# Restructured start of the SP load queue: the last two item-feature loads and the first adjacency loads into the slots they share

A Trainium2 kernel in raw Bass, reviewed for correctness before it was run.

## The reference

~~~python
import numpy as np
import jax
import jax.numpy as jnp
def _softmax(x, axis=-1):
    return jax.nn.softmax(x, axis=axis)
def _gelu(x):
    return jax.nn.gelu(x, approximate=True)
def _silu(x):
    return jax.nn.silu(x)
def _sigmoid(x):
    return jax.nn.sigmoid(x)
def _layernorm(x, axis=-1, eps=1e-05):
    m = jnp.mean(x, axis=axis, keepdims=True)
    v = jnp.var(x, axis=axis, keepdims=True)
    return (x - m) / jnp.sqrt(v + eps)
def _scatter_add(tgt, idx, src, axis=0):
    return tgt.at[idx].add(src)
def _segment_sum(src, seg, n):
    return jax.ops.segment_sum(src, seg, n)
kernel_name = 'mk_adj_preln_d2_adj_r2_d45499'
def setup_inputs(seed: int=0):
    np.random.seed(seed)
    _w = jnp.asarray
    def _rec_inputs():
        import jax
        import jax.numpy as jnp
        _gk = jax.random.key(seed)
        x = -8.776e-05 + 1 * jax.random.normal(jax.random.fold_in(_gk, 1), (10000, 128), jnp.float32)
        _a = jax.random.bernoulli(jax.random.fold_in(_gk, 2), 0.0016, (10000, 10000))
        _a = jnp.logical_or(_a, jnp.eye(10000, dtype=bool))
        _af = _a.astype(jnp.float32)
        _af = _af * jax.random.uniform(jax.random.fold_in(_gk, 3), (10000, 10000), jnp.float32, 0.05, 1)
        adj = _af
        return (x, adj)
    x, adj = _rec_inputs()
    def _L0_gnn_setup():
        import jax, jax.numpy as jnp
        import numpy as np
        N_USER = 10000
        N_ITEM = 10000
        HID = 128
        key = jax.random.key(seed)
        k1, k2, k3, k4, k5, k6, k7 = jax.random.split(key, 7)
        scale = 1.0 / np.sqrt(HID)
        return {'user_feat': jax.random.normal(k1, (N_USER, HID), dtype=jnp.float32), 'item_feat': jax.random.normal(k2, (N_ITEM, HID), dtype=jnp.float32), 'adj': jax.random.uniform(k3, (N_USER, N_ITEM), dtype=jnp.float32), 'W_item': jax.random.uniform(k4, (HID, HID), dtype=jnp.float32, minval=-scale, maxval=scale), 'b_item': jax.random.uniform(k5, (HID,), dtype=jnp.float32, minval=-scale, maxval=scale), 'W_user': jax.random.uniform(k6, (HID, HID), dtype=jnp.float32, minval=-scale, maxval=scale), 'b_user': jax.random.uniform(k7, (HID,), dtype=jnp.float32, minval=-scale, maxval=scale)}
    _L0_gnn_all = _L0_gnn_setup()
    _L0_gnn_in = {k: v for k, v in _L0_gnn_all.items() if k in ('item_feat', 'W_item', 'b_item', 'W_user', 'b_user')}
    del _L0_gnn_all
    def _L1_gnn_setup():
        import jax, jax.numpy as jnp
        import numpy as np
        key = jax.random.key(seed)
        k1, k2, k3, k4 = jax.random.split(key, 4)
        N, F_in, F_out = (4096, 128, 128)
        x = jax.random.normal(k1, (N, F_in), dtype=jnp.float32)
        adj = jax.random.uniform(k2, (N, N), dtype=jnp.float32)
        lim = 1.0 / np.sqrt(F_in)
        W = jax.random.uniform(k3, (F_out, F_in), dtype=jnp.float32, minval=-lim, maxval=lim)
        b = jax.random.uniform(k4, (F_out,), dtype=jnp.float32, minval=-lim, maxval=lim)
        return {'x': x, 'adj': adj, 'W': W, 'b': b}
    _L1_gnn_all = _L1_gnn_setup()
    _L1_gnn_in = {k: v for k, v in _L1_gnn_all.items() if k in ('W', 'b')}
    del _L1_gnn_all
    return {'x': x, 'adj': adj, 'L0_gnn_item_feat': _L0_gnn_in['item_feat'], 'L0_gnn_W_item': _L0_gnn_in['W_item'], 'L0_gnn_b_item': _L0_gnn_in['b_item'], 'L0_gnn_W_user': _L0_gnn_in['W_user'], 'L0_gnn_b_user': _L0_gnn_in['b_user'], 'L1_gnn_W': _L1_gnn_in['W'], 'L1_gnn_b': _L1_gnn_in['b']}
def reference(x, adj, L0_gnn_item_feat, L0_gnn_W_item, L0_gnn_b_item, L0_gnn_W_user, L0_gnn_b_user, L1_gnn_W, L1_gnn_b):
    import jax
    import jax.numpy as jnp
    def _L0_gnn_ref(user_feat, item_feat, adj, W_item, b_item, W_user, b_user):
        import jax, jax.numpy as jnp
        import numpy as np
        N_USER = 10000
        N_ITEM = 10000
        HID = 128
        h = item_feat @ W_item.T + b_item
        b = user_feat @ W_user.T + b_user
        return jax.nn.relu(adj @ h + b)
    def _L1_gnn_ref(x, adj, W, b):
        import jax, jax.numpy as jnp
        import numpy as np
        N = adj.shape[0]
        adj = adj + jnp.eye(N, dtype=adj.dtype)
        deg = adj.sum(axis=1)
        deg_inv_sqrt = deg ** (-0.5)
        deg_inv_sqrt = jnp.where(jnp.isinf(deg_inv_sqrt), 0.0, deg_inv_sqrt)
        adj_normalized = deg_inv_sqrt[:, None] * adj * deg_inv_sqrt[None, :]
        support = x @ W.T + b
        return adj_normalized @ support
    h = jnp.maximum(_layernorm(x, axis=-1), 0.0)
    x = x + _L0_gnn_ref(h, L0_gnn_item_feat, adj, L0_gnn_W_item, L0_gnn_b_item, L0_gnn_W_user, L0_gnn_b_user)
    h = jnp.maximum(_layernorm(x, axis=-1), 0.0)
    x = x + _L1_gnn_ref(h, adj, L1_gnn_W, L1_gnn_b)
    return x
_drawn_inputs = setup_inputs
def setup_inputs(seed=0):
    import zlib
    import numpy as np
    out = dict(_drawn_inputs(seed))
    spreads = {}
    factors = {}
    for name, (base, spread) in spreads.items():
        noise = np.random.default_rng([zlib.crc32(name.encode()), seed]).standard_normal(out[name].shape)
        drawn = base * np.exp(spread * noise) if base else spread * noise
        out[name] = jnp.asarray(drawn.astype(out[name].dtype))
    for name, factor in factors.items():
        out[name] = (out[name] * factor).astype(out[name].dtype)
    return out
~~~

## The kernel before

This version passed the check below.

Parts that the change does not touch are left out, as marked.

~~~python
import concourse.bass as bass
from concourse import mybir
from contextlib import ExitStack
F32 = mybir.dt.float32
F32R = mybir.dt.float32r
ALU = mybir.AluOpType
ACT = mybir.ActivationFunctionType
N = 10000
F = 128
ROWS = 125
CHUNKS = 4
BLOCK = ROWS * CHUNKS
BLOCKS = N // BLOCK
GROUP = CHUNKS * BLOCK
SECTION = 4
SECTIONS = BLOCKS // SECTION
SLOTS = 4
PER_SLOT = BLOCKS // SLOTS
PARTED = 12
WHOLE = BLOCKS - PARTED
HELD = [6, 8, PARTED, PARTED, PARTED]
FRESH = [(), (), (), (12, 13, 14, 16), (12, 13, 14, 16)]
SPLITS = [held + len(fresh) for held, fresh in zip(HELD, FRESH)]
LATER = range(min(HELD), PARTED)
SCRATCH = 1024
HALF = GROUP // 2
RING = 4
LN_EPS = 1e-5
def done(n):
    return n + 1
def stored(n):
    return 16 * (n + 1)
def loaded(n):
    return 16 * n
def wait_alone(eng, semaphore, value, passed):
    eng.wait_ge(semaphore, value)
    eng.sem_inc(passed, 1)
def is_split(g, section):
    return g < HELD[section] or g in FRESH[section]
def fresh_before(b, section):
    per_block = [sum(2 if g < SECTION * q else 1 for g in fresh) for q, fresh in enumerate(FRESH)]
    return SECTION * sum(per_block[:section]) + per_block[section] * (b - SECTION * section)
def halves_until(b, section):
    return 2 * (SECTION * sum(SPLITS[:section]) + SPLITS[section] * (b - SECTION * section))
def natives_until(b, section):
    return (SECTION * (BLOCKS * section - sum(SPLITS[:section]))
            + (BLOCKS - SPLITS[section]) * (b - SECTION * section))
def tensor_lead(g, section):
    layers = 2 if g < SECTION * section else 1
    return layers * (3 if is_split(g, section) else 4) * CHUNKS - (20 if is_split(g, section) else 12)
def column_blocks(section):
    known = SECTION * section
    last = [known - 1] if section else []
    natives = [g for g in range(known, BLOCKS) if not is_split(g, section)]
    out = natives[:3]
    left = [g for g in range(BLOCKS) if g not in out + last]
    n, lead = len(left), 0
    share = sum(tensor_lead(g, section) for g in left) / n
    for i in range(n):
        turn = (i + 2) * len(FRESH[section]) // n > sum(g in FRESH[section] for g in out)
        choice = [g for g in left if (g in FRESH[section]) == turn]
        best = min(choice or left, key=lambda g: (abs(lead + tensor_lead(g, section) - share * (i + 1)), g))
        left.remove(best)
        lead += tensor_lead(best, section)
        out.append(best)
    return out + last
def second_split(v, g):
    return v > 0
def second_blocks(v):
    return list(range(BLOCKS - SECTION * (v + 1), BLOCKS))
def splits_in(v):
    return sum(second_split(v, g) for g in second_blocks(v))
def halves_before(t, v):
    return (halves_until(BLOCKS, SECTIONS - 1)
            + 2 * (SECTION * sum(splits_in(u) for u in range(v)) + splits_in(v) * (t - SECTION * v)))
def natives_before(t, v):
    natives = [SECTION * (u + 1) - splits_in(u) for u in range(v + 1)]
    return natives_until(BLOCKS, SECTIONS - 1) + SECTION * sum(natives[:v]) + natives[v] * (t - SECTION * v)
def loads_before(section_index):
    return PER_SLOT * BLOCKS + SECTION * section_index * (section_index + 1) // 2
def gnn_two_layers(nc, x, adj_t, item_t, w_item_t, b_item4, w_user_t, b_user, w_out_t, b_out4, out):
    ctx = ExitStack()
    with ctx:
        def sb(name, shape, dt=F32):
            return ctx.enter_context(nc.sbuf_tensor(name, shape, dt))
        def bank(name):
            return ctx.enter_context(nc.psum_tensor(name, [128, 512], F32))
        def sem(name):
            return ctx.enter_context(nc.semaphore(name))
        x1_dram = nc.dram_tensor("x1_dram", (BLOCKS, ROWS, CHUNKS * F), F32, kind="Internal").ap()
        part_dram = nc.dram_tensor("part_dram", (BLOCKS, F, BLOCK), F32, kind="Internal").ap()
        h_high = sb("h_high", [ROWS, PARTED * CHUNKS * F], F32R)
        h_low = sb("h_low", [ROWS, PARTED * CHUNKS * F], F32R)
        h_whole = sb("h_whole", [ROWS, WHOLE * CHUNKS * F])
        s_high = sb("s_high", [ROWS, PARTED * CHUNKS * F], F32R)
        s_low = sb("s_low", [ROWS, PARTED * CHUNKS * F], F32R)
        s_whole = sb("s_whole", [ROWS, WHOLE * CHUNKS * F])
        adj_high = [sb(f"adj_high{i}", [ROWS, HALF], F32R) for i in range(RING)]
        adj_low = [sb(f"adj_low{i}", [ROWS, HALF], F32R) for i in range(RING)]
        d_sb = sb("d_sb", [ROWS, BLOCKS * CHUNKS])
        adj_sb = [sb(f"adj{i}", [128, GROUP]) for i in range(SLOTS)]
        acc = sb("acc", [128, GROUP])
        fresh_high = [sb(f"fresh_high{i}", [ROWS, CHUNKS * F], F32R) for i in range(2)]
        fresh_low = [sb(f"fresh_low{i}", [ROWS, CHUNKS * F], F32R) for i in range(2)]
        ident = sb("ident", [128, 128])
        ones_col = sb("ones_col", [128, 1])
        minus_half = sb("minus_half", [ROWS, CHUNKS])
        wu = sb("wu", [F, F])
        wo = sb("wo", [F, F])
        bu = sb("bu", [F, 1])
        bo_all = sb("bo_all", [ROWS, CHUNKS * F])
        x_in = sb("x_in", [ROWS, CHUNKS, F])
        normed = sb("normed", [ROWS, CHUNKS, F])
        x1 = sb("x1", [ROWS, CHUNKS, F])
        turned = sb("turned", [F, BLOCK])
        r_t = sb("r_t", [F, BLOCK])
        part = sb("part", [F, BLOCK])
        fold = turned
        w_item = fold[:, 0:F]
        ones_row = fold[0:1, F:2 * F]
        items = [adj_sb[2], adj_sb[3], acc, adj_sb[2], adj_sb[3]]
        bi_all = x1[:, :, :].rearrange("p c f -> p (c f)")
        h_tmp = [normed[:, :, :].rearrange("p c f -> p (c f)"), x_in[:, :, :].rearrange("p c f -> p (c f)")]
        b_item_row, b_out_row = h_tmp[0][0:1, :], h_tmp[1][0:1, :]
        stats = {k: sb(f"stats_{k}", [ROWS, CHUNKS, 6]) for k in "u2"}
        shift = {k: sb(f"shift_{k}", [ROWS, CHUNKS]) for k in "u2"}
        mv = {k: sb(f"mv_{k}", [ROWS, CHUNKS, 2]) for k in "u2"}
        var = {k: sb(f"var_{k}", [ROWS, CHUNKS]) for k in "u2"}
        rstd = {k: sb(f"rstd_{k}", [ROWS, CHUNKS]) for k in "u2"}
        deg0 = sb("deg0", [ROWS, CHUNKS])
        deg1 = sb("deg1", [ROWS, CHUNKS])
        dpow = sb("dpow", [ROWS, CHUNKS])
        dcur = sb("dcur", [ROWS, CHUNKS])
        z1, z2, ps_u, ps_r, ps_h, ps_s, ps_d = (bank(n) for n in ("z1", "z2", "ps_u", "ps_r", "ps_h", "ps_s", "ps_d"))
        z_banks = [z1, z2]
        h_banks = [ps_s, ps_r, z1, z2]
        consts_in = sem("consts_in")
        consts_set = sem("consts_set")
        w_item_in = sem("w_item_in")
        bias_rows_in = sem("bias_rows_in")
        ident_zero = sem("ident_zero")
        item_in = [sem(f"item_in{i}") for i in range(len(items))]
        bias_mm = sem("bias_mm")
        bias_done = sem("bias_done")
        h_mm = sem("h_mm")
        adj_in = [sem(f"adj_in{i}") for i in range(SLOTS)]
        highs_made = sem("highs_made")
        lows_made = sem("lows_made")
        fresh_highs = sem("fresh_highs")
        fresh_lows = sem("fresh_lows")
        halves_used = sem("halves_used")
        natives_used = sem("natives_used")
        row_sums = sem("row_sums")
        waits_passed = sem("waits_passed")
        STAGES = ("u_stats", "u_aggr", "u_var", "u_rstd", "u_shift", "u_norm", "u_turned", "u_relu", "u_added",
                  "z1_summed", "r_relu", "r_turned", "x1_made", "l2_stats", "l2_aggr", "l2_var", "l2_rstd", "l2_shift",
                  "h2_norm", "h2_turned", "h2_relu", "sup_mm", "sup_bias", "s_scaled", "s_high", "s_made",
                  "fold_half", "fold_made", "deg_mm", "deg_zero", "deg_safe", "deg_pow", "d_cur", "d_made",
                  "part_made", "zt_made", "zt_turned", "out_made")
        STAGES_DMA = ("xu_in", "xr_in", "x1_stored", "part_stored", "part_in", "x1_in", "out_stored")
        S = {n: sem(n) for n in STAGES + STAGES_DMA}
        part_zero = sem("part_zero")
        h_sum = sem("h_sum")
        h_high_made = sem("h_high_made")
        h_low_made = sem("h_low_made")
        held_high = sem("held_high")
        held_low = sem("held_low")
        block = ctx.enter_context(nc.Block())
        def first_pass(eng, body):
            cuts = sorted({0, 1, PARTED, PARTED + 1} | {SECTION * q for q in range(1, SECTIONS + 1)})
            for lo, hi in zip(cuts[:-1], cuts[1:]):
                if hi - lo == 1:
                    body(lo, lo // SECTION, lo == 0)
                else:
                    with eng.Fori(lo, hi) as b:
                        body(b, lo // SECTION, False)
        def before_is_parted(b, section):
            return b <= PARTED if isinstance(b, int) else section < PARTED // SECTION
        def fresh_features(g, section):
            if g not in FRESH[section]:
                return []
            return [(0, h_whole, g - PARTED)] + ([(1, s_whole, g - PARTED)] if g < SECTION * section else [])
        def later_whole(g):
            return WHOLE - len(LATER) + g - LATER[0]
        def second_pass(eng, body):
            for t in range(SECTION):
                body(t, 0, t == 0, t % 2)
            for v in range(1, SECTIONS):
                with eng.Fori(SECTION * v, SECTION * (v + 1) - 1, 2) as t:
                    body(t, v, False, 0)
                    body(t + 1, v, False, 1)
        def whole_block(features, i):
            return features[:, i * CHUNKS * F:(i + 1) * CHUNKS * F]
        def h_of(i):
            return whole_block(s_whole, later_whole(i)) if i in LATER else h_tmp[i % 2]
        def second_loads(t, v, p):
            return loads_before(v) + (v + 1) * (t - SECTION * v) + p // SLOTS
        @block.sync
        def _(sp):
            sp.dma_start(w_item, w_item_t).then_inc(w_item_in, 16)
            for i in range(3):
                sp.dma_start(items[i][:, :], item_t[i]).then_inc(item_in[i], 16)
            for dst, src in ((wu[:, :], w_user_t), (wo[:, :], w_out_t), (bu[:, :], b_user)):
                sp.dma_start(dst, src).then_inc(consts_in, 16)
            after_items = []
            def natives_up_to(section, p):
                return sum(not is_split(g, section) for g in column_blocks(section)[:p + 1])
            def pass1(b, section, first):
                for p, g in enumerate(column_blocks(section)):
                    if not (first and p < SLOTS):
                        wait_alone(sp, row_sums, BLOCKS * b + p - SLOTS + 1, waits_passed)
                        if p >= SLOTS:
                            natives = natives_until(b, section) + natives_up_to(section, p - SLOTS)
                        else:
                            natives = natives_until(b, section) - min(
                                BLOCKS - SPLITS[q] - natives_up_to(q, BLOCKS - SLOTS + p)
                                for q in (max(section - 1, 0), section))
                        if not first or natives > 0:
                            wait_alone(sp, natives_used, natives, waits_passed)
                    if first and p in (2, 3):
                        sp.wait_ge(h_mm, SLOTS * (p - 1))
                        sp.dma_start(items[p + 1][:, :], item_t[p + 1]).then_inc(item_in[p + 1], 16)
                        after_items.append((p, g))
                        if p == 3:
                            for q, h in after_items:
                                sp.wait_ge(h_mm, SLOTS * (q + 2))
                                sp.dma_start(adj_sb[q][:, :], adj_t[b, h]).then_inc(adj_in[q], 16)
                        continue
                    sp.dma_start(adj_sb[p % SLOTS][:, :], adj_t[b, g]).then_inc(adj_in[p % SLOTS], 16)
            def pass2(t, v, first, half):
                order = second_blocks(v)
                for p, g in enumerate(order):
                    if first:
                        sp.wait_ge(row_sums, BLOCKS * BLOCKS - SLOTS + 1 + p)
                        sp.wait_ge(natives_used, natives_until(BLOCKS - 1, SECTIONS - 1)
                                   + natives_up_to(SECTIONS - 1, BLOCKS - SLOTS + p))
                    elif v == 0:
                        sp.wait_ge(natives_used, natives_before(t - 1, v) + p + 1)
                    else:
                        if p < SLOTS:
                            natives = natives_before(t, v) - (SLOTS - 1 - p)
                            halves = halves_before(t, v) - 2 * (SLOTS - 1 - p)
                        else:
                            natives = natives_before(t, v) + sum(not second_split(v, q) for q in order[:p - SLOTS + 1])
                            halves = halves_before(t, v) + 2 * sum(second_split(v, q) for q in order[:p - SLOTS + 1])
                        wait_alone(sp, natives_used, natives, waits_passed)
                        wait_alone(sp, lows_made, halves, waits_passed)
                    sp.dma_start(adj_sb[p % SLOTS][:, :], adj_t[BLOCKS - 1 - t, g]).then_inc(adj_in[p % SLOTS], 16)
            first_pass(sp, pass1)
            second_pass(sp, pass2)
        @block.gpsimd
        def _(pool):
            for name in ("u_rstd", "l2_rstd", "deg_pow"):
                pool.sem_inc(S[name], 1)
            pool.memset(ident[:, :], 0.0).then_inc(ident_zero, 1)
            pool.memset(ones_col[:, :], 1.0).then_inc(consts_set, 1)
            pool.memset(ones_row, 1.0).then_inc(consts_set, 1)
            pool.memset(minus_half[:, :], -0.5).then_inc(consts_set, 1)
            pool.wait_ge(ident_zero, 1)
            pool.affine_select(out=ident[:, :], in_=ident[:, :], compare_op=ALU.not_equal, fill=1.0, base=0,
                               pattern=[[-1, 128]], channel_multiplier=1).then_inc(consts_set, 1)
            pool.wait_ge(consts_set, 4)
            def power(dst, src, wait_on, signal, k):
                pool.wait_ge(S[wait_on], done(k + 1))
                pool.tensor_tensor(dst[:, :], src[:, :], minus_half[:, :], ALU.pow).then_inc(S[signal], 1)
            def load_x(dst, src, signal):
                pool.dma_start(dst[:, :, :].rearrange("p c f -> p (c f)"), src).then_inc(S[signal], 16)
            def end_of_block(e):
                load_x(x_in, x[e], "xr_in")
                power(dpow, deg1, "deg_safe", "deg_pow", e)
                power(rstd["2"], var["2"], "l2_var", "l2_rstd", e)
            def pass1(b, section, first):
                if first:
                    pool.wait_ge(h_high_made, PARTED)
                    pool.wait_ge(h_low_made, PARTED)
                else:
                    wait_alone(pool, S["u_norm"], done(b), waits_passed)
                    wait_alone(pool, S["x1_made"], done(b - 1), waits_passed)
                load_x(x_in, x[b], "xu_in")
                power(rstd["u"], var["u"], "u_var", "u_rstd", b)
                if not first:
                    wait_alone(pool, S["u_norm"], done(b + 1), waits_passed)
                    end_of_block(b - 1)
            def pass2(t, v, first, half):
                if first:
                    wait_alone(pool, S["x1_made"], done(BLOCKS - 1), waits_passed)
                    end_of_block(BLOCKS - 1)
                    pool.wait_ge(S["x1_stored"], stored(BLOCKS))
                    pool.wait_ge(S["part_stored"], loaded(BLOCKS))
                wait_alone(pool, S["zt_made"], done(t), waits_passed)
                pool.dma_start(part[:, :], part_dram[BLOCKS - 1 - t]).then_inc(S["part_in"], 16)
                wait_alone(pool, S["out_made"], done(t), waits_passed)
                load_x(x1, x1_dram[BLOCKS - 1 - t], "x1_in")
            first_pass(pool, pass1)
            second_pass(pool, pass2)
        @block.scalar
        def _(act):
            for dst, src in ((b_item_row, b_item4), (b_out_row, b_out4)):
                act.dma_start(dst, src).then_inc(bias_rows_in, 16)
            for name in ("u_relu", "r_relu", "h2_relu", "part_made", "u_norm", "h2_norm", "s_scaled", "s_high"):
                act.sem_inc(S[name], 1)
            for name in ("x1_stored", "out_stored"):
                act.sem_inc(S[name], 16)
            act.wait_ge(part_zero, 1)
            for b in range(SECTION):
                act.dma_start(part_dram[b], part[:, :]).then_inc(S["part_stored"], 16)
            act.wait_ge(consts_in, 48)
            for i in range(PARTED):
                act.wait_ge(h_sum, i + 1)
                act.activation(whole_block(h_high, i), h_of(i), ACT.Copy).then_inc(h_high_made, 1)
            def apply_norm(src, key, prefix, k, signal):
                act.wait_ge(S[prefix + "_shift"], done(k + 1))
                for c in range(CHUNKS):
                    last = act.activation(normed[:, c, :], src[:, c, :], ACT.Identity, bias=shift[key][:, c:c + 1],
                                          scale=rstd[key][:, c:c + 1])
                last.then_inc(S[signal], 1)
            def scale_s(e, split):
                act.wait_ge(S["sup_bias"], done(e + 1))
                for c in range(CHUNKS):
                    last = act.activation(normed[:, c, :], normed[:, c, :], ACT.Copy, scale=dcur[:, c:c + 1])
                last.then_inc(S["s_scaled"], 1)
                act.wait_ge(S["s_scaled"], done(e + 1))
                to = s_high[:, bass.ts(e, CHUNKS * F)] if split else s_whole[:, bass.ts(e - PARTED, CHUNKS * F)]
                act.activation(to, normed[:, :, :].rearrange("p c f -> p (c f)"), ACT.Copy).then_inc(S["s_high"], 1)
            def round_half(m, ring, p, half):
                if not isinstance(m, int) or m >= RING:
                    act.wait_ge(halves_used, m - RING + 1)
                act.activation(adj_high[ring % RING][:, :], adj_sb[p % SLOTS][0:ROWS, half * HALF:(half + 1) * HALF],
                               ACT.Copy).then_inc(highs_made, 1)
            def store_x1(e):
                act.wait_ge(S["s_made"], done(e + 1))
                act.dma_start(x1_dram[e], x1[:, :, :].rearrange("p c f -> p (c f)")).then_inc(S["x1_stored"], 16)
            def relu_h2(e):
                act.wait_ge(S["h2_turned"], done(e + 1))
                act.activation(turned[:, :], ps_h[:, 0:BLOCK], ACT.Relu).then_inc(S["h2_relu"], 1)
            def pass1(b, section, first):
                n = 0
                fresh_used = 0
                for p, g in enumerate(column_blocks(section)):
                    if p == 4:
                        if not first:
                            act.wait_ge(S["s_made"], done(b - 1))
                        apply_norm(x_in, "u", "u", b, "u_norm")
                    if p == 8:
                        act.wait_ge(S["u_turned"], done(b + 1))
                        if not first:
                            act.wait_ge(S["sup_mm"], done(b - 1))
                        act.activation(turned[:, :], ps_u[:, 0:BLOCK], ACT.Relu).then_inc(S["u_relu"], 1)
                    if p == 10 and not first:
                        apply_norm(x1, "2", "l2", b - 1, "h2_norm")
                    if p == 13 and not first:
                        act.wait_ge(S["u_added"], done(b + 1))
                        relu_h2(b - 1)
                    if p == 17 and not first:
                        scale_s(b - 1, before_is_parted(b, section))
                    if p == BLOCKS - 1 and not first:
                        store_x1(b - 1)
                    for layer, features, i in fresh_features(g, section):
                        act.wait_ge(halves_used, halves_until(b, section) + fresh_used)
                        act.activation(fresh_high[layer][:, :], whole_block(features, i), ACT.Copy).then_inc(
                            fresh_highs, 1)
                    if is_split(g, section):
                        if g in FRESH[section]:
                            fresh_used = n + 2
                        act.wait_ge(adj_in[p % SLOTS], 16 * (PER_SLOT * b + p // SLOTS + 1))
                        for half in range(2):
                            round_half(halves_until(b, section) + n, n, p, half)
                            n += 1
                if section:
                    act.wait_ge(S["z1_summed"], done(b - SECTION + 1))
                else:
                    act.wait_ge(halves_used, halves_until(b + 1, section))
                    act.wait_ge(natives_used, natives_until(b + 1, section))
                act.wait_ge(S["r_turned"], done(b))
                act.activation(r_t[:, :], z1[:, 0:BLOCK], ACT.Relu, bias=bu[:, 0:1]).then_inc(S["r_relu"], 1)
                if section:
                    act.wait_ge(halves_used, halves_until(b + 1, section))
                    act.wait_ge(natives_used, natives_until(b + 1, section))
                    act.wait_ge(S["part_stored"], loaded(b))
                    act.activation(part[:, :], z2[:, 0:BLOCK], ACT.Copy).then_inc(S["part_made"], 1)
                    act.wait_ge(S["part_made"], done(b - SECTION + 1))
                    act.dma_start(part_dram[b], part[:, :]).then_inc(S["part_stored"], 16)
            def store_out(t):
                act.wait_ge(S["out_made"], done(t + 1))
                act.dma_start(out[BLOCKS - 1 - t], normed[:, :, :].rearrange("p c f -> p (c f)")).then_inc(
                    S["out_stored"], 16)
            def pass2(t, v, first, half):
                if first:
                    apply_norm(x1, "2", "l2", BLOCKS - 1, "h2_norm")
                    relu_h2(BLOCKS - 1)
                    scale_s(BLOCKS - 1, False)
                    store_x1(BLOCKS - 1)
                    act.wait_ge(halves_used, halves_until(BLOCKS, SECTIONS - 1))
                    for g in range(WHOLE):
                        act.activation(whole_block(h_high, g), whole_block(s_whole, g), ACT.Copy).then_inc(held_high, 1)
                n = 0
                for p, g in enumerate(second_blocks(v)):
                    if p == (9 if v > 1 else 7 if v else 3) and not first:
                        store_out(t - 1)
                    if second_split(v, g):
                        act.wait_ge(adj_in[p % SLOTS], 16 * (second_loads(t, v, p) + 1))
                        for h in range(2):
                            round_half(halves_before(t, v) + n, n, p, h)
                            n += 1
            first_pass(act, pass1)
            second_pass(act, pass2)
            store_out(BLOCKS - 1)
            act.wait_ge(S["out_stored"], stored(BLOCKS))
        @block.vector
        def _(dve):
            for name in ("u_stats", "u_aggr", "u_var", "u_shift", "x1_made", "l2_stats", "l2_aggr", "l2_var",
                         "l2_shift", "sup_bias", "s_made", "fold_half",
                         "fold_made", "deg_zero", "deg_safe", "d_cur", "d_made", "zt_made", "out_made"):
                dve.sem_inc(S[name], 1)
            dve.memset(part[:, :], 0.0).then_inc(part_zero, 1)
            dve.wait_ge(bias_mm, 2)
            dve.tensor_copy(bi_all, ps_u[0:ROWS, :]).then_inc(bias_done, 1)
            dve.tensor_copy(bo_all[:, :], ps_h[0:ROWS, :]).then_inc(bias_done, 1)
            dve.wait_ge(bias_done, 2)
            for i in range(BLOCKS):
                to = h_of(i) if i < PARTED else whole_block(h_whole, i - PARTED)
                if 2 <= i < PARTED:
                    dve.wait_ge(h_low_made, i - 1)
                dve.wait_ge(h_mm, i + 1)
                dve.tensor_tensor(to, h_banks[i % 4][0:ROWS, :], bi_all, ALU.add).then_inc(h_sum, 1)
                j = i - 1
# ... lines 427 to 481 left out
            def take_low(m, ring, p, half):
                if not isinstance(m, int) or m >= RING:
                    dve.wait_ge(halves_used, m - RING + 1)
                dve.wait_ge(highs_made, m + 1)
                dve.tensor_tensor(adj_low[ring % RING][:, :], adj_sb[p % SLOTS][0:ROWS, half * HALF:(half + 1) * HALF],
                                  adj_high[ring % RING][:, :].bitcast(F32), ALU.subtract).then_inc(lows_made, 1)
            def pass1(b, section, first):
                n = 0
                fresh = 0
                for p, g in enumerate(column_blocks(section)):
# ... lines 492 to 514 left out
                    if is_split(g, section):
                        for half in range(2):
                            take_low(halves_until(b, section) + n, n, p, half)
                            n += 1
                    dve.wait_ge(adj_in[p % SLOTS], 16 * (PER_SLOT * b + p // SLOTS + 1))
                    if p == 1:
                        if not first:
                            dve.wait_ge(S["fold_made"], done(b))
                        dve.tensor_tensor(acc[0:ROWS, :], adj_sb[0][0:ROWS, :], adj_sb[1][0:ROWS, :], ALU.add).then_inc(
                            row_sums, 2)
                    if p > 1:
                        dve.wait_ge(row_sums, BLOCKS * b + p)
                        dve.tensor_tensor(acc[0:ROWS, :], acc[0:ROWS, :], adj_sb[p % SLOTS][0:ROWS, :],
                                          ALU.add).then_inc(row_sums, 1)
                dve.wait_ge(row_sums, BLOCKS * (b + 1))
# ... lines 530 to 554 left out
            def pass2(t, v, first, half):
# ... lines 556 to 567 left out
                for p, g in enumerate(second_blocks(v)):
                    if p == (2 if v else 0) and not first:
                        take_sum(t, v, 1 - half)
                    if p == (7 if v else 1) and not first:
                        finish(t - 1)
                    if second_split(v, g):
# ... lines 574 to 581 left out
        def _(pe):
# ... lines 583 to 590 left out
            for i in range(BLOCKS):
                ps = h_banks[i % 4]
                if i % CHUNKS == 0:
                    pe.wait_ge(item_in[i // CHUNKS], 16)
                if i >= 4:
                    pe.wait_ge(h_sum, i - 3)
                for c in range(CHUNKS):
                    at = (i % CHUNKS * CHUNKS + c) * ROWS
                    last = pe.matmul(ps[0:ROWS, c * F:(c + 1) * F], items[i // CHUNKS][:, at:at + ROWS], w_item,
                                     start=True, stop=True)
                last.then_inc(h_mm, 1)
            pe.wait_ge(consts_in, 48)
            pe.wait_ge(h_low_made, PARTED)
# ... lines 604 to 607 left out
            def native_products(z, features, i, p, starts, ends):
                for c in range(CHUNKS):
                    last = pe.matmul(z[:, 0:BLOCK], tile(features, i, c),
                                     adj_sb[p % SLOTS][0:ROWS, c * BLOCK:(c + 1) * BLOCK],
                                     start=starts and c == 0, stop=ends and c == CHUNKS - 1)
                return last
            def split_products(z, high, low, i, ring, half, starts, ends):
                a_high, a_low = adj_high[ring % RING], adj_low[ring % RING]
                for j in range(CHUNKS // 2):
                    c = half * CHUNKS // 2 + j
                    at = slice(j * BLOCK, (j + 1) * BLOCK)
                    pe.matmul(z[:, 0:BLOCK], tile(high, i, c), a_high[:, at], start=starts and c == 0, stop=False)
                    pe.matmul(z[:, 0:BLOCK], tile(low, i, c), a_high[:, at], start=False, stop=False)
                    last = pe.matmul(z[:, 0:BLOCK], tile(high, i, c), a_low[:, at], start=False,
                                     stop=ends and c == CHUNKS - 1)
                return last
            def turn_rows(ps, src, signal):
# ... lines 625 to 653 left out
            def pass1(b, section, first):
# ... lines 655 to 661 left out
                for p, g in enumerate(order):
                    ends = p == BLOCKS - 1
                    pe.wait_ge(adj_in[p % SLOTS], 16 * (PER_SLOT * b + p // SLOTS + 1))
                    if p in both[:1]:
                        pe.wait_ge(S["part_made"], done(b - SECTION))
                        pe.wait_ge(S["s_made"], done(known - 1))
                    if ends and section:
                        pe.wait_ge(S["s_made"], done(known))
                    if is_split(g, section):
# ... lines 671 to 676 left out
                        for half in range(2):
                            pe.wait_ge(lows_made, halves_until(b, section) + n + 1)
                            last = split_products(z1, *by_layer[0], n, half, p == 0, ends)
                            if ends and half and section:
                                last.then_inc(S["z1_summed"], 1)
                            if g < known:
# ... lines 683 to 685 left out
                    else:
                        h, i = (s_whole, later_whole(g)) if g in LATER else (h_whole, g - PARTED)
                        last = native_products(z1, h, i, p, p == 0, ends)
                        if ends and section:
                            last.then_inc(S["z1_summed"], 1)
                        if g < known:
# ... lines 692 to 710 left out
            def pass2(t, v, first, half):
                order = second_blocks(v)
                z = z_banks[half]
                if first:
                    degree_sums(BLOCKS - 1)
                    pe.wait_ge(S["r_relu"], done(BLOCKS))
                    pe.wait_ge(S["part_made"], done(BLOCKS - SECTION))
                elif not (v == 0 and t < 2):
                    pe.wait_ge(S["zt_made"], done(t - 1))
                if v == 1:
                    pe.wait_ge(held_low, WHOLE)
                n = 0
                for p, g in enumerate(order):
                    starts, ends = p == 0, p == len(order) - 1
                    pe.wait_ge(adj_in[p % SLOTS], 16 * (second_loads(t, v, p) + 1))
                    if first and ends:
                        support(BLOCKS - 1)
                        pe.wait_ge(S["s_made"], done(BLOCKS))
# ... lines 729 to 734 left out
                    else:
                        native_products(z, s_whole, g - PARTED, p, starts, ends).then_inc(natives_used, 1)
                    if first and p == 0:
                        turn_r(BLOCKS - 1)
                    if first and p == 1:
                        turn_h2(BLOCKS - 1)
                    if not first and p == min(3, SECTION * (v + 1) - 3):
                        turn_sum(t - 1)
            def turn_sum(t):
# ... lines 744 to 749 left out
def build(nc, shapes):
    def dram(name, shape, kind="ExternalInput"):
        return nc.dram_tensor(name, shape, F32, kind=kind).ap()
# ... lines 753 to 755 left out
def kernel(x, adj, L0_gnn_item_feat, L0_gnn_W_item, L0_gnn_b_item, L0_gnn_W_user, L0_gnn_b_user, L1_gnn_W, L1_gnn_b):
# ... lines 757 to 762 left out
    adj = np.asarray(adj)
    adj_t = np.zeros((BLOCKS, BLOCKS, 128, CHUNKS, BLOCK), adj.dtype)
    adj_t[:, :, :ROWS] = adj.reshape(BLOCKS, BLOCK, BLOCKS, CHUNKS, ROWS).transpose(0, 2, 4, 3, 1)
    arrays = {
        "in_x": by_chunks(np.asarray(x)),
        "in_adj_t": adj_t.reshape(BLOCKS, BLOCKS, 128, GROUP),
        "in_item_t": np.ascontiguousarray(np.asarray(L0_gnn_item_feat).reshape(
            SECTIONS, GROUP, F).transpose(0, 2, 1)),
        "in_w_item_t": np.ascontiguousarray(np.asarray(L0_gnn_W_item).T),
        "in_b_item": np.tile(np.asarray(L0_gnn_b_item), CHUNKS).reshape(1, CHUNKS * F),
# ... lines 773 to 775 left out
        "in_b_out": np.tile(np.asarray(L1_gnn_b), CHUNKS).reshape(1, CHUNKS * F),
    }
    nc = bacc.Bacc("TRN2", target_bir_lowering=False, num_devices=1, dynamic_dma_scratch_size=SCRATCH)
    build(nc, [(n, a.shape) for n, a in arrays.items()])
    r = run_bass_kernel_spmd(nc, [arrays], core_ids=[0])
    got = r.results[0]["out_0_dram"]
    return got.reshape(BLOCKS, ROWS, CHUNKS, F).transpose(0, 2, 1, 3).reshape(N, F)
~~~

## The change

At the start of the first pass, `adj_sb[2]` and `adj_sb[3]` carry item-feature groups before they carry adjacency blocks. The change drops the deferred list `after_items` and the `continue`. It issues both remaining item loads together at `p == 2`, and lets slots 2 and 3 reach the ordinary adjacency load behind one extra wait on `h_mm`. Thresholds are now written with `CHUNKS`, since they count blocks of an item group rather than ring slots.

~~~diff
--- before.py
+++ after.py
@@ -201,9 +201,8 @@
             for i in range(3):
                 sp.dma_start(items[i][:, :], item_t[i]).then_inc(item_in[i], 16)
             for dst, src in ((wu[:, :], w_user_t), (wo[:, :], w_out_t), (bu[:, :], b_user)):
                 sp.dma_start(dst, src).then_inc(consts_in, 16)
-            after_items = []
             def natives_up_to(section, p):
                 return sum(not is_split(g, section) for g in column_blocks(section)[:p + 1])
             def pass1(b, section, first):
                 for p, g in enumerate(column_blocks(section)):
@@ -216,17 +215,14 @@
                                 BLOCKS - SPLITS[q] - natives_up_to(q, BLOCKS - SLOTS + p)
                                 for q in (max(section - 1, 0), section))
                         if not first or natives > 0:
                             wait_alone(sp, natives_used, natives, waits_passed)
+                    if first and p == 2:
+                        for q in (2, 3):
+                            sp.wait_ge(h_mm, CHUNKS * (q - 1))
+                            sp.dma_start(items[q + 1][:, :], item_t[q + 1]).then_inc(item_in[q + 1], 16)
                     if first and p in (2, 3):
-                        sp.wait_ge(h_mm, SLOTS * (p - 1))
-                        sp.dma_start(items[p + 1][:, :], item_t[p + 1]).then_inc(item_in[p + 1], 16)
-                        after_items.append((p, g))
-                        if p == 3:
-                            for q, h in after_items:
-                                sp.wait_ge(h_mm, SLOTS * (q + 2))
-                                sp.dma_start(adj_sb[q][:, :], adj_t[b, h]).then_inc(adj_in[q], 16)
-                        continue
+                        sp.wait_ge(h_mm, CHUNKS * (p + 2))
                     sp.dma_start(adj_sb[p % SLOTS][:, :], adj_t[b, g]).then_inc(adj_in[p % SLOTS], 16)
             def pass2(t, v, first, half):
                 order = second_blocks(v)
                 for p, g in enumerate(order):
~~~

## The check

The check is the build for the chip, then a run in the instruction-level simulator with its race detector on. The run must end, and the outputs must be finite and agree with the reference within bounds. The ways it can end:

A. it passes
B. a data race: two accesses to the same memory (SBUF, PSUM or DRAM) that nothing orders, a PSUM bank conflict among them
C. a semaphore race: a wait that different increments can meet, or an increment or clear that is not ordered with a wait and can change what the wait sees
D. deadlock or hang: instructions wait on each other for ever, whether the build finds the cycle, the simulator stops, or the run times out
E. NaN or inf turns up in an output or on the way
F. wrong values: finite, but they differ from the reference by more than the check allows
G. a read of memory that was never written or still holds another tile's data, or an access out of bounds
H. the build refuses the kernel: no space, an operand or instruction that the hardware rules do not allow, or a check of the builder such as low-precision accumulation
I. the chip stops the program with an error

## The review, before the run

The edit is confined to the SP queue, and only to the trip with `first` true. `first_pass` passes `lo == 0`, so that is the unrolled body for `b = 0`. All later trips skip both new branches and emit what they emitted before.

**SP stream for b = 0, before.** Load slot 0; load slot 1; wait `h_mm` 4; load `items[3]`; wait 8; load `items[4]`; wait 16; load `adj_sb[2]`; wait 20; load `adj_sb[3]`.

**SP stream for b = 0, after.**
- p = 0 and p = 1 load plainly.
- At p = 2 the loop `for q in (2, 3)` gives wait `CHUNKS * 1 = 4`, load `items[3]`, wait `CHUNKS * 2 = 8`, load `items[4]`.
- The common path then waits `CHUNKS * (2 + 2) = 16` and loads `adj_sb[2]`.
- p = 3 waits 20 and loads `adj_sb[3]`.

`SLOTS` and `CHUNKS` are both 4, so the two streams match instruction for instruction, including operands and semaphores.

**Overwriting a slot still read by matmuls.** `items = [adj_sb[2], adj_sb[3], acc, adj_sb[2], adj_sb[3]]`. PE raises `h_mm` once per block, on the last matmul, and reads `items[i // CHUNKS]`. Group 0 is finished at 4, group 1 at 8, group 3 at 16 and group 4 at 20. Each overwrite waits for exactly the group that last used its slot.

**Item load against the adjacency load into the same slot.** Queue order alone would not order the writes of two DMAs. Here PE waits `item_in[3]` for 16 before block 12, and `h_mm` cannot reach 16 until blocks 12 to 15 have read that data. The item DMA has therefore landed before SP issues the adjacency load. Slot 3 follows the same chain through `item_in[4]` and 20.

**Deadlock.** This is the place that deserves the least trust, because SP now blocks on 16 inside the p = 2 trip. Reaching 16 needs `items[3]`, already issued. Reaching 20 needs `items[4]`, also issued before that wait. PE's other condition, `pe.wait_ge(h_sum, i - 3)`, depends on DVE. DVE depends on `bias_done` and `h_low_made`, and ACT's high halves depend on `consts_in` at 48. SP issued those three constant loads before pass 1. None of these producers needs an adjacency load, so the waits drain.

**Duplicate or missing loads.** Removing `continue` makes p = 2 and p = 3 fall through to the common `dma_start`, while the inner adjacency load is gone. Each slot gets one load. Over block 0, slot 2 serves p = 2, 6, 10, 14, 18, which is five loads and equals `PER_SLOT`. Waits of the form `16 * (PER_SLOT * b + p // SLOTS + 1)` still line up.

**Indices.** The old list carried `(p, g)`; the common path uses the same current `g` with `adj_t[b, g]` and `p % SLOTS`. `items[q + 1]` with q = 2, 3 gives 3 and 4, as before.

**Skipped waits.** `if not (first and p < SLOTS)` still exempts p = 0 to 3. At p = 4 the `row_sums` and `natives_used` waits are unchanged.

**Semaphore races.** `h_mm` has one incrementing engine, PE, and rising thresholds. `item_in[3]` and `item_in[4]` each receive one DMA. No wait, increment or `waits_passed` step was added or removed.

**Python scope.** The new `q` is local to `pass1`. The generator over `q` in the `natives` expression has its own scope. `after_items` was local to the SP block, which is shown in full, and has no remaining reader there.

**acc as items[2].** DVE first writes `acc` after its own loop has waited for `h_mm` 20. That is untouched.

**Shapes, numerics, uninitialised reads.** Tiles, PSUM banks, dtypes and arithmetic are unchanged. The item slices end at column 2000, the tile's width.

Every suspicion reduces to the same emitted program, and that program passed.

Chances: A 97%, B 0.7%, C 0.4%, D 0.8%, E 0.1%, F 0.5%, G 0.2%, H 0.2%, I 0.1%.

Forecast: A

## The result

The version passed the check.

## Which parts matter

Each of these was run through the same check:

- the change without its part at lines 205 to 205 (from `after_items = []`) of the kernel before: passed the check

## Why

The change is confined to the SP queue's unrolled trip for block 0. There `first` is true because `first_pass` calls `body(lo, lo // SECTION, lo == 0)`. With `SLOTS = 4` and `CHUNKS = 4`, the version before and the version after emit the same SP sequence for p = 0 to 3:

- load `adj_sb[0]`, load `adj_sb[1]`
- wait `h_mm` 4, load `items[3]`
- wait `h_mm` 8, load `items[4]`
- wait `h_mm` 16, load `adj_sb[2]`
- wait `h_mm` 20, load `adj_sb[3]`

Before, the branch for p = 2 and p = 3 with its deferred list produced this order. After, the inner loop over q = 2, 3 and the extra wait ahead of the common load produce it. The version before passed, so an identical stream should pass too, and it did.

**Slots used again.** `items = [adj_sb[2], adj_sb[3], acc, adj_sb[2], adj_sb[3]]` makes slot 2 hold group 0, then group 3, then an adjacency block. PE raises `h_mm` once per item block through `last.then_inc(h_mm, 1)`. Group 0 is therefore read out at 4, group 1 at 8, group 3 at 16 and group 4 at 20.

`sp.wait_ge(h_mm, CHUNKS * (q - 1))` gives 4 and 8, and `sp.wait_ge(h_mm, CHUNKS * (p + 2))` gives 16 and 20. Had the second wait kept the factor `(p - 1)`, both adjacency loads could have started with `h_mm` at 8, which SP has already waited for by then, before PE had read groups 3 and 4 (not run).

**Two DMAs into one slot.** The Trainium skill's page on DMA says that sharing a queue does not order one DMA's writes against another's, and that the completion semaphore does. SP does not wait on `item_in[3]` itself. PE does, in `pe.wait_ge(item_in[i // CHUNKS], 16)` ahead of block 12, and SP's wait for 16 on `h_mm` needs blocks 12 to 15. The item load has landed by then. Slot 3 follows the same chain through `item_in[4]` and 20.

**Progress.** In SP's code order, `items[3]` and `items[4]` are both issued before the wait for 16. In PE's code order, the wait on `item_in[3]` stands before block 12. If the load of `items[3]` had been placed after SP's wait for 16, PE would have stopped with `h_mm` at 12 and SP would have waited for ever (not run).

PE's other wait, `pe.wait_ge(h_sum, i - 3)`, leads to DVE. The waits of DVE's loop that are printed, on `h_low_made` and `h_mm`, do not ask for an adjacency block. ACT's wait `act.wait_ge(consts_in, 48)` is met by three loads that SP issues before its first pass.

**Load counts.** Removing `continue` sends p = 2 and p = 3 to the common `dma_start`, and the inner adjacency load is gone. Each slot still receives one load per turn, five per block, which matches `16 * (PER_SLOT * b + p // SLOTS + 1)`. Keeping the inner load as well would have raised `adj_in` too far and let readers through early (not run).

**Part left out.** The one such run kept `after_items = []` and applied everything else, and it passed. After the change nothing reads that list, so removing it has no effect on the emitted program.

**Not settled.** No run weakened one of the `h_mm` waits or moved an item load, so the need for each is shown by reading only. Lines 427 to 481 and 583 to 590 are not printed, so the full chain behind `h_sum` and `h_low_made` rests on the passing runs.

## On a chip

The pass shows order and values in the simulator and gives no timing, and no run on a chip is shown. By the Trainium skill's page on DMA, data counts as landed only at the full increment of 16; the printed waits on `item_in` and `adj_in` use full multiples of 16. The emitted SP stream is the same on both sides, so the change adds no exposure on a chip to what the version before already had.

## The review in hindsight

The forecast was right. The step that decided it was writing out SP's stream for block 0 on both sides and noting that "`SLOTS` and `CHUNKS` are both 4, so the two streams match instruction for instruction". Once that holds, every hazard reduces to the version that had already passed.

The closing of the DMA-against-DMA hazard through `item_in[3]` and `h_mm` at 16 was also sound, because it did not lean on queue order.

One phrase is loose. The deadlock paragraph says the place deserves least trust "because SP now blocks on 16 inside the p = 2 trip". The trip is unrolled Python, and the wait for 16 stands at the same position in the emitted stream as before, so nothing new is exposed there. The producers were then traced as far as the printed code goes; the claim that none of them needs an adjacency load also covers lines that are not printed.

## What to carry to other kernels

When a change rearranges Python that emits an unrolled prologue, list every emitted wait, increment and DMA in order on both sides with operands and numbers filled in, and look for any entry that differs. Where a buffer serves two kinds of load in turn, check that the second load waits for a reader's count which itself needed the first load's completion semaphore, since a shared queue does not order the two. After a `continue` or a deferred list is removed, count the loads per slot against the readers' thresholds again.
